# A change to a kernel

A Trainium2 kernel in Tile for eight cores. Each change is traced through the code before it is run; then its result is given, and at the end why.

## The inputs

From the reference program:

~~~python
kernel_name = 'mk_seq_postln_d1_jaxref_r8_f17f9a'
~~~

The reference program's inputs, by name, type and shape, before any split over the cores:

~~~text
L0_attn_x: bfloat16 [1, 1024, 512]
L0_attn_wq: bfloat16 [512, 4096]
L0_attn_wk: bfloat16 [512, 1024]
L0_attn_wv: bfloat16 [512, 1024]
L0_attn_wo: bfloat16 [4096, 512]
L0_ffn_ln_w: bfloat16 [512]
L0_ffn_gate_w: bfloat16 [1792, 512]
L0_ffn_up_w: bfloat16 [1792, 512]
L0_ffn_down_w: bfloat16 [512, 1792]
~~~

## The kernel

This version passes the check below.

~~~python
import numpy as np
import ml_dtypes
import concourse.bass as bass
from concourse import mybir
from concourse.libnrt import PhysicalAddress, get_dma_mask_from_physical
BF = mybir.dt.bfloat16
F32 = mybir.dt.float32
ALU = mybir.AluOpType
ACTF = mybir.ActivationFunctionType
ET = mybir.EngineType
T, HID, HD, NH = 1024, 512, 128, 4
GROUPS = [list(range(8))]
IT = 112
RMS_EPS = 1e-5
LN_EPS = 1e-5
SCALE = float(1.0 / np.sqrt(HD))
RL_LO, RL_HI = float(np.exp(-60.0)), float(np.exp(40.0))
T0 = (5, 0)
NT = (3, 5)
M = (48, 80)
def input_shard_spec():
    c = ("core_a", "core_b", "hbm")
    return {
        "L0_attn_wq": (None, c),
        "L0_attn_wk": (None, c),
        "L0_attn_wv": (None, c),
        "L0_ffn_ln_w": (c,),
        "L0_ffn_gate_w": (None, c),
        "L0_ffn_up_w": (None, c),
        "L0_ffn_down_w": (None, c),
    }
def _rank0(arm):
    k = int(arm) % 128
    for dst in range(k - k % 8, k - k % 8 + 8):
        pa = PhysicalAddress.from_phys(dst, node_id=arm.node_id_4)
        if pa.to_logical() == arm.logical - arm.logical % 8:
            return pa, get_dma_mask_from_physical(k, dst)
def _rope_tables():
    THETA, FACTOR, HI_FF, LO_FF, ORIG_MAX = (500000.0, 8.0, 4.0, 1.0, 1024)
    inv = 1.0 / THETA ** (np.arange(0, HD, 2, dtype=np.float64) / HD)
    wavelen = 2.0 * np.pi / inv
    low_wl = ORIG_MAX / LO_FF
    high_wl = ORIG_MAX / HI_FF
    smooth = (ORIG_MAX / wavelen - LO_FF) / (HI_FF - LO_FF)
    scaled = np.where(wavelen > low_wl, inv / FACTOR, inv)
    mid = (wavelen <= low_wl) & (wavelen >= high_wl)
    scaled = np.where(mid, (1 - smooth) * inv / FACTOR + smooth * inv, scaled)
    inv = scaled.astype(np.float32)
    pos = np.arange(T, dtype=np.float32)
    fr = pos[:, None] * inv[None, :]
    emb = np.concatenate([fr, fr], axis=-1)
    return np.cos(emb).T.copy(), np.sin(emb).T.copy()
def kernel(tc, ins, outs):
    nc = tc.nc
    out = outs[0]
    x = ins["L0_attn_x"]
    cos_np, sin_np = _rope_tables()
    sin_np[64:128] *= -1.0
    tab = nc.inline_tensor(
        np.concatenate([cos_np, sin_np], axis=1).astype(ml_dtypes.bfloat16), name="ropetab"
    )
    with (
        tc.sbuf_pool(name="w", bufs=1) as wp,
        tc.sbuf_pool(name="pt", bufs=4) as pp,
        tc.sbuf_pool(name="tmp", bufs=2) as tp,
        tc.psum_pool(name="ps_s", bufs=2) as ps_s,
        tc.psum_pool(name="ps_o", bufs=2) as ps_o,
        tc.psum_pool(name="ps_m", bufs=2) as ps_m,
    ):
        warm = wp.tile([128, 512], BF, name="warm")
        nc.vector.memset(warm[:], 0.0)
        warm2 = wp.tile([128, 1], BF, name="warm2")
        ident_t = wp.tile([128, 128], BF, name="ident")
        ident = ident_t[:]
        mask_t = wp.tile([128, 128], BF, name="mask")
        mask = mask_t[:]
        x_sb = wp.tile([128, 2880], BF, name="x_sb")
        xs = x_sb[:, 0:2048].rearrange("p (t h) -> p t h", t=4)
        xo = wp.tile([128, 256], BF, name="xo")
        xoT = wp.tile([128, 2, 128], BF, name="xoT")
        wq = wp.tile([128, 4, 512], BF, name="wq")
        wk = wp.tile([128, 4, 128], BF, name="wk")
        wv = wp.tile([128, 4, 128], BF, name="wv")
        wo = wp.tile([128, 32, 512], BF, name="wo")
        tabs = wp.tile([128, 2, T], BF, name="tabs")
        gw = wp.tile([128, 7, 128], BF, name="gw")
        uw = wp.tile([128, 7, 128], BF, name="uw", tag="gu")
        dw = wp.tile([128, 4, 2 * IT], BF, name="dw")
        lnw = wp.tile([128, 1], BF, name="lnw")
        xres = [wp.tile([80, HID], BF, name=f"xres{c}") for c in range(2)]
        z0 = wp.tile([80, HID], BF, name="z0")
        nx0 = wp.tile([128, HID], BF, name="nx0")
        aoT0 = wp.tile([128, 4, 80], BF, name="aoT0")
        nc.gpsimd.memset(ident, 1.0)
        nc.gpsimd.affine_select(
            ident, ident, pattern=[[1, 128]], compare_op=ALU.is_equal, fill=0.0, base=0, channel_multiplier=-1
        )
        nc.gpsimd.memset(mask, 1.0)
        nc.gpsimd.affine_select(
            mask, mask, pattern=[[1, 128]], compare_op=ALU.is_ge, fill=0.0, base=0, channel_multiplier=-1
        )
        slab = wp.tile([128, 2, 7, 128], BF, name="slab")
        wall = wp.tile([128, 8, 1792], BF, name="wall")
        dwall = wp.tile([128, 7, 1024], BF, name="dwall")
        send = [wp.tile([128, NT[c], NH, 128], BF, name=f"send{c}") for c in (0, 1)]
        recv_t = [wp.tile([(128, 80)[c], 8, HID], BF, name=f"recv{c}") for c in (0, 1)]
        recv = [recv_t[c][0 : M[c]] for c in (0, 1)]
        nc.vector.memset(recv_t[0][:], 0.0)
        res = [wp.tile([M[c], HID], BF, name=f"res{c}") for c in range(2)]
        gat_t = wp.tile([128, 7, HID], BF, name="gat")
        gat = [gat_t[80:128], gat_t[0:80]]
        cnt = wp.tile([1, 16], BF, name="cnt")
        cnts = wp.tile([1, 8, 16], BF, name="cnts")
        rls = wp.tile([128, NH, 8], F32, name="rls")
        bad = wp.tile([128, 32], F32, name="bad")
        badc = wp.tile([128, 1], BF, name="badc")
        ones = wp.tile([128, 80], BF, name="ones")
        flag_f = wp.tile([1, 1], F32, name="flag_f")
        flag = wp.tile([1, 1], mybir.dt.int32, name="flag")
        nc.gpsimd.memset(ones[:], 1.0)
        nc.gpsimd.memset(cnt[:], 0.0)
        eps = wp.tile([80, 1], F32, name="eps")
        nc.gpsimd.memset(eps[:], LN_EPS)
        mhalf = wp.tile([80, 1], F32, name="mhalf")
        nc.gpsimd.memset(mhalf[:], -0.5)
        lnwc = wp.tile([128, 1], F32, name="lnwc")
        v1 = wp.tile([128, 8, 129], BF, name="v1")
        nc.gpsimd.memset(v1[:, :, 128:129], 1.0)
        xTa = wp.tile([128, 4, 512], BF, name="xTa")
        xTb = wp.tile([128, 8, 256], BF, name="xTb")
        xTbv = xTb[:].rearrange("p (t a) (j c) -> p t a j c", a=2, j=2)
        kq = wp.tile([128, 1 + NH, T], BF, name="kq")
        aTv = lambda v: v.rearrange("p (k m) -> p k m", k=8)
        xaf, xbf = xTa[:].rearrange("p a b -> p (a b)"), xTb[:].rearrange("p a b -> p (a b)")
        aT = [
            [aTv(xbf[:, 384 * g : 384 * g + 384]) for g in range(4)],
            [aTv(xaf[:, 640 * g : 640 * g + 640]) for g in range(3)] + [aTv(x_sb[:, 2240:2880])],
        ]
        hTs = [x_sb[:, 1120 * c : 1120 * c + 1120].rearrange("p (n m) -> p n m", n=14) for c in (0, 1)]
        dwp = gw[:].rearrange("p a b -> p (a b)").rearrange("p (k n i) -> p k n i", k=4, n=14)
        shared = [xTb[:], wall[:], dwall[:], cnts[:], gat[0], gat[1]] + recv
        cx = {}
        with (
            tc.collective(replica_groups=GROUPS, shared_outs=shared, sems=8) as cc,
            tc.manual_schedule(engines={ET.PE, ET.SP, ET.Activation}),
        ):
            cx["cc"], cx["sems"] = cc, cc.sems
            xv = x[0].rearrange("(t p) h -> p t h", p=128)
            tabv = tab[:, :].rearrange("p (c t) -> p c t", c=2)
            def load_x(eng, t, n=1):
                eng.dma_start(out=xs[:, t : t + n, :], in_=xv[:, t : t + n, :])
            load_x(nc.sync, 0)
            load_x(nc.scalar, 1)
            load_x(nc.sync, 2)
            load_x(nc.scalar, 3)
            def load_w(eng, wt, key, n0, n1):
                eng.dma_start(
                    out=wt[:].rearrange("p (a j) n -> p a j n", a=2)[:, :, :, n0:n1],
                    in_=ins[key].rearrange("(a p j) n -> p a j n", a=2, j=2)[:, :, :, n0:n1],
                )
            load_w(nc.sync, wk, "L0_attn_wk", 0, 128)
            pid = nc.sync.partition_id()
            nc.sync.dma_start(
                out=xo[:],
                in_=x[0, 512:1024]
                .rearrange("(t p) (a c) -> t p a c", p=128, a=2)[bass.ds(pid // 2, 1), :, bass.ds(pid % 2, 1), :]
                .rearrange("t p a c -> p (t a c)"),
            )
            for a in range(2):
                nc.scalar.dma_start(
                    out=wq[:, 2 * a : 2 * a + 2].rearrange("p j n -> p (j n)"),
                    in_=ins["L0_attn_wq"].rearrange("(a p j) n -> a p (j n)", a=2, j=2)[a],
                )
            nc.sync.dma_start(out=tabs[:, :, 0:512], in_=tabv[:, :, 0:512])
            load_w(nc.sync, wv, "L0_attn_wv", 0, 128)
            nc.sync.dma_start(out=tabs[:, :, 512:1024], in_=tabv[:, :, 512:1024])
            def zeros():
                for t in (xres[0], z0, nx0, aoT0):
                    nc.gpsimd.memset(t[:], 0.0)
            def zero_gat():
                for arm in tc.SwitchCoreId([ET.Pool]):
                    if arm.logical % 8:
                        nc.gpsimd.memset(gat_t[:], 0.0)
            def load_gu():
                for b in range(2):
                    nc.sync.dma_start(
                        out=lnw[64 * b : 64 * b + 64, :], in_=ins["L0_ffn_ln_w"].rearrange("(p o) -> p o", o=1)
                    )
                nc.gpsimd.tensor_scalar_mul(lnwc[:], lnw[:], float((1.0 + RMS_EPS) ** -0.5))
                for wt, key in ((gw, "L0_ffn_gate_w"), (uw, "L0_ffn_up_w")):
                    nc.sync.dma_start(
                        out=wt[:].rearrange("p j c -> p (j c)"),
                        in_=ins[key].rearrange("(p n) h -> p (n h)", p=128),
                    )
            def load_dw():
                nc.sync.dma_start(out=dw[:], in_=ins["L0_ffn_down_w"].rearrange("(k p) n -> p k n", p=128))
            def load_rest():
                xr = x[0].rearrange("(m r) h -> m r h", r=8)
                for c in (1, 0):
                    nc.sync.dma_start(
                        out=xres[c][0 : M[c]],
                        in_=xr[16 * T0[c] : 16 * T0[c] + M[c], bass.ds(pid, 1), :].rearrange("m r h -> m (r h)"),
                    )
                wov = ins["L0_attn_wo"].rearrange("(k p) n -> p k n", p=128)
                for i in range(2):
                    nc.sync.dma_start(out=wo[:, 16 * i : 16 * i + 16], in_=wov[:, 16 * i : 16 * i + 16])
            nc.scalar.activation(warm2[:], warm[:, 0:1], ACTF.Exp)
            pw = ps_m.tile([128, 512], F32, name="psm")
            for _ in range(4):
                nc.tensor.matmul(pw[:], warm[:, 0:128], warm[:], start=True, stop=True)
            st = {}
            def xtr(t):
                pool, name = ((ps_s, "pss"), (ps_m, "psm"))[t // 2]
                pt = pool.tile([128, 4, 128], BF, name=name)
                for k in range(4):
                    c = 256 * (k // 2)
                    nc.tensor.transpose(pt[:, k, :], xs[:, t, c + k % 2 : c + 256 : 2], ident)
                nc.vector.tensor_copy(xTa[:, :, bass.ts(t, 128)], pt[:])
            def share_x():
                pt = ps_s.tile([128, 2, 128], BF, name="pss")
                for j in range(2):
                    nc.tensor.transpose(pt[:, j, :], xo[:, j:256:2], ident)
                nc.scalar.copy(xoT[:], pt[:])
                nc.scalar.copy(lnw[:], xoT[:, 0, 0:1])
                cc, sem = cx["cc"], cx["sems"][7]
                inc = cc.remote_dma_broadcast_einops(
                    xTb[:], xoT[:].rearrange("p j c -> p (j c)"), remote_sem=sem, repeat="R p f -> S p R f"
                )
                cc.wait_inc(sem, inc, acquire=[xTb[:]])
            def proj_rope(units, psum, pool_t1=False, defer=False, own=False):
                pool, name = psum
                raw, t1, t2 = (
                    tp.tile([128, 1, 512], BF, name=n + "o", bufs=1) if own else tp.tile([128, 2, 512], BF, name=n)
                    for n in ("raw", "t1", "t2")
                )
                for b, (ii, hf) in enumerate(units):
                    ps = pool.tile([128, 512], F32, name=name)
                    n = 256 if (ii, hf) == (0, 0) else 512
                    for o in range(0, 512, n):
                        for k in range(4):
                            w = wk[:, k, :] if ii == 0 else wq[:, k, 128 * ii - 128 : 128 * ii]
                            if hf:
                                nc.tensor.matmul(
                                    ps[:].rearrange("p (t c) -> p t c", t=4), w, xTbv[:, :, k // 2, k % 2, :],
                                    start=k == 0, stop=k == 3,
                                )
                            else:
                                nc.tensor.matmul(
                                    ps[:, o : o + n], w, xTa[:, k, o : o + n], start=k == 0, stop=k == 3
                                )
                    if (ii, hf) == (1, 0):
                        share_x()
                    cos, sin = (tabs[:, a, bass.ts(hf, 512)] for a in range(2))
                    nc.scalar.copy(raw[:, b], ps[:])
                    (nc.gpsimd if pool_t1 else nc.vector).tensor_mul(t1[:, b], raw[:, b], cos)
                    def rest(b=b, ii=ii, hf=hf, sin=sin):
                        nc.vector.tensor_mul(t2[0:64, b], raw[64:128, b], sin[64:128])
                        nc.vector.tensor_mul(t2[64:128, b], raw[0:64, b], sin[0:64])
                        nc.vector.tensor_add(kq[:, ii, bass.ts(hf, 512)], t1[:, b], t2[:, b])
                    if not (defer and b == len(units) - 1):
                        rest()
                return rest
            def vproj(g):
                pv = ps_m.tile([128, 4, 128], F32, name="psm")
                for t in range(4):
                    for k in range(4):
                        nc.tensor.matmul(
                            pv[:, t, :], xTbv[:, t, k // 2, k % 2, :] if g else xTa[:, k, bass.ts(t, 128)], wv[:, k, :], start=k == 0, stop=k == 3
                        )
                nc.scalar.copy(v1[:, 4 * g : 4 * g + 4, 0:128], pv[:])
            def slab_gu(wi, wt):
                pt = ps_m.tile([128, 7, 128], BF, name="psm")
                for j in range(7):
                    nc.tensor.transpose(pt[:, j, :], wt[:, j, :], ident)
                nc.vector.tensor_scalar(slab[:, wi], pt[:], lnwc[:], None, op0=ALU.mult)
            def permute_d():
                nc.vector.tensor_copy(dwp.rearrange("p k n i -> p k i n"), dw[:].rearrange("p k (i n) -> p k i n", n=14))
            def slab_d():
                dslab = wp.tile([IT, 1024], BF, name="dslab", tag="gu")
                pt = ps_m.tile([IT, 2, 512], BF, name="psm")
                for a in range(2):
                    for k in range(4):
                        nc.tensor.transpose(
                            pt[:, a, bass.ts(k, 128)],
                            dwp[:, k, 7 * a : 7 * a + 7, :].rearrange("p n i -> p (n i)"), ident,
                        )
                nc.vector.tensor_copy(dslab[:], pt[:].rearrange("p a b -> p (a b)"))
                return dslab
            def gather(dst, src, sem):
                cc = cx["cc"]
                inc = cc.remote_dma_broadcast_einops(
                    dst, src.rearrange_multi_partition("(n i) c -> n i c", i=16), remote_sem=sem,
                    repeat="R n i c -> S (R i) n c",
                )
                cc.wait_inc(sem, inc, acquire=[dst])
            PLAN = {
                1: (
                    ([(0, 0, 0, 0, 4), (1, 0, 1, 1, 3)], (0, 4, 2)),
                    (
                        [(0, 0, 2, 2, 2), (0, 2, 3, 3, 1), (0, 3, 0, 4, 1)]
                        + [(1, 0, 4, 4, 1), (1, 1, 1, 4, 1), (1, 2, 2, 4, 1), (1, 3, 3, 4, 1)],
                        (0, 2, 3),
                    ),
                ),
                0: (
                    ([(0, 0, 0, 5, 3), (1, 0, 1, 5, 3)], None),
                    ([(0, 0, 2, 5, 3), (1, 0, 3, 5, 3)], None),
                    ([(0, 0, 4, 5, 3), (1, 0, 5, 5, 3)], (3, 1, 1)),
                    ([(0, 0, 6, 6, 2), (0, 2, 7, 7, 1)], (0, 2, 2)),
                ),
            }
            def s_group(c, h, g):
                if g == 0:
                    st[c, h] = dict(P=pp.tile([128, 2816], BF, name="P"), at={}, tot=0)
                d = st[c, h]
                blocks, diag = PLAN[c][g]
                ps = ps_s.tile([128, 2, 512], F32, name="pss")
                n0 = sum(b[4] for b in blocks if b[0] == 0)
                n1 = sum(b[4] for b in blocks if b[0] == 1)
                for bank, o, j, t, n in blocks:
                    nc.tensor.matmul(
                        ps[:, bank, 128 * o : 128 * (o + n)], kq[:, 0, bass.ts(j, 128)],
                        kq[:, 1 + h, 128 * t : 128 * (t + n)], start=True, stop=True,
                    )
                    for i in range(n):
                        d["at"][j, t + i] = d["tot"] + 128 * (n0 * bank + o + i)
                dst = d["P"][:, d["tot"] : d["tot"] + 128 * (n0 + n1)]
                if n0 == n1:
                    dst, src = dst.rearrange("p (b q) -> p b q", b=2), ps[:, :, 0 : 128 * n0]
                else:
                    src = ps[:].rearrange("p a b -> p (a b)")[:, 0 : 128 * (n0 + n1)]
                nc.scalar.activation(dst, src, ACTF.Exp, scale=SCALE)
                if diag:
                    o, step, n = diag
                    o = d["tot"] + 128 * o
                    blk = d["P"][:, o : o + 128 * step * n].rearrange("p (b q) -> p b q", b=n)[:, :, 0:128]
                    nc.vector.tensor_mul(blk, blk, mask.unsqueeze(1).to_broadcast([128, n, 128]))
                d["tot"] += 128 * (n0 + n1)
            def av(c, h, ts, psum=(ps_o, "pso")):
                d = st[c, h]
                n, t0 = len(ts), ts[0]
                po = psum[0].tile([128, 3, 129], F32, name=psum[1])
                for i, ti in enumerate(ts):
                    t = T0[c] + ti
                    for j in range(t + 1):
                        o = d["at"][j, t]
                        nc.tensor.matmul(po[:, i, :], d["P"][:, o : o + 128], v1[:, j, :], start=j == 0, stop=j == t)
                rl = rls[:, h, T0[c] + t0 : T0[c] + t0 + n]
                nc.vector.reciprocal(rl, po[:, 0:n, 128])
                nc.vector.tensor_mul(
                    send[c][:, t0 : t0 + n, h, :], po[:, 0:n, 0:128], rl.unsqueeze(2).to_broadcast([128, n, 128])
                )
            def exchange(c):
                cc, sem = cx["cc"], cx["sems"][1 + c]
                inc = cc.remote_dma_broadcast_einops(
                    recv[c], send[c][:].rearrange("p t h d -> p t (h d)"), remote_sem=sem,
                    rearrange="R (a S) t c -> S (t a) R c",
                )
                cc.wait_inc(sem, inc, acquire=[recv[c]])
            def ln_stats(halves, m):
                s6 = tp.tile([80, 2, 6], F32, name="s6")
                for i in range(2):
                    nc.vector.bn_stats(s6[0:m, i], halves[i])
                mv = tp.tile([80, 2], F32, name="mv")
                nc.vector.bn_aggr(mv[0:m], s6[0:m])
                return mv
            def ln_scale(mv, m, rms, pool_nb=False):
                rs = tp.tile([80, 1], F32, name=f"rs{rms}")
                eps = LN_EPS * RMS_EPS / (1.0 + RMS_EPS) if rms else LN_EPS
                vv = tp.tile([80, 1], F32, name=f"vv{rms}")
                nc.vector.tensor_scalar_add(vv[0:m], mv[0:m, 1:2], eps)
                nc.gpsimd.tensor_tensor(rs[0:m], vv[0:m], mhalf[0:m], op=ALU.pow)
                nb = tp.tile([80, 1], F32, name=f"nb{rms}")
                if pool_nb:
                    nc.gpsimd.tensor_scalar(nb[0:m], rs[0:m], mv[0:m, 0:1], -1.0, op0=ALU.mult, op1=ALU.mult)
                else:
                    nc.vector.scalar_tensor_tensor(
                        nb[0:m], rs[0:m], -1.0, mv[0:m, 0:1], op0=ALU.mult, op1=ALU.mult
                    )
                return rs, nb
            def ln_apply(dst, halves, mv, rs, nb, m, both, perm=False):
                for i in (1, 0):
                    d, src = dst[:, bass.ts(i, 256)], halves[i]
                    if perm:
                        d = dst.rearrange("m (k x) -> m k x", k=4)[:, :, 64 * i : 64 * i + 64]
                        d = d.rearrange("m k (r i) -> m k r i", r=4)
                        src = src.rearrange("m (r k i) -> m k r i", k=4, r=4)
                    if i == 0 and both:
                        nc.vector.tensor_scalar(d, src, mv[0:m, 0:1], rs[0:m], op0=ALU.subtract, op1=ALU.mult)
                    else:
                        nc.scalar.activation(d, src, ACTF.Identity, scale=rs[0:m], bias=nb[0:m])
            fs = [{}, {}]
            def tr(c, g, psum=(ps_m, "psm"), copy=nc.vector.tensor_copy):
                m = M[c]
                pt = psum[0].tile([128, 8, m], BF, name=psum[1])
                for i in range(8):
                    k = 8 * g + i
                    nc.tensor.transpose(
                        pt[:, i, :], recv_t[c][:, k // 4, bass.ts(k % 4, 128)], ident[0 : (128, 80)[c], 0:m]
                    )
                copy(aT[c][g], pt[:])
            def oproj(c, g, part=False, ks=range(8)):
                m = M[c]
                if g == 0 and "py" not in fs[c]:
                    fs[c]["py"] = ps_m.tile([128, 4, 128], F32, name="psm")
                    for hc in range(4):
                        nc.tensor.matmul(
                            fs[c]["py"][:, hc, 0:m], xres[c][:, bass.ts(hc, 128)], ident[0:80, 0:m], start=hc == 0,
                            stop=False, skip_group_check=True,
                        )
                    if part:
                        return
                py = fs[c]["py"]
                for k in [8 * g + k for k in ks]:
                    for hc in range(4):
                        nc.tensor.matmul(
                            py[:, hc, 0:m], wo[:, k, bass.ts(hc, 128)], aT[c][g][:, k % 8, :], start=False,
                            stop=k == 31 and hc == 3, skip_group_check=True,
                        )
                if g == 3:
                    yT = aoT0 if c == 0 else tp.tile([128, 4, 80], BF, name="aoT", bufs=1)
                    for b in (0, 2) if c == 1 else (0,):
                        e = b + 2 if c == 1 else 4
                        nc.vector.tensor_copy(yT[:, b:e, 0:m], py[:, b:e, 0:m])
                    fs[c]["aoT"] = yT
            def transpose_rows(halves, yT, m):
                for i in range(len(halves)):
                    for b in range(2):
                        nc.tensor.matmul(
                            halves[i][:, bass.ts(b, 128)], yT[:, 2 * i + b, 0:m], ident, start=b == 0, stop=b == 1,
                            skip_group_check=True,
                        )
            def resid(c):
                m = M[c]
                tiles = [ps_o.tile([128, 256], F32, name="pso")[:] for i in range(2)]
                transpose_rows([t[0:80] for t in tiles], fs[c]["aoT"], 80)
                halves = [t[0:m] for t in tiles]
                mv = ln_stats(halves, m)
                fs[c].update(halves=halves, mv=mv)
                scale(c, "rms")
            def scale(c, what):
                fs[c][what] = ln_scale(fs[c]["mv"], M[c], int(what == "rms"), True)
            def apply(c, what):
                m, f = M[c], fs[c]
                t = {"z": z0, "nx": nx0}[what] if c == 0 else tp.tile([80, HID], BF, name=what, bufs=1)
                rs, nb = f["rms" if what == "nx" else "ln"]
                ln_apply(t[0:m], f["halves"], f["mv"], rs, nb, m, what == "nx", what == "nx")
                f[what] = t
            def nxtr(c):
                m = M[c]
                K = (128, 80)[c]
                pt = ps_m.tile([128, 4, 128], BF, name="psm")
                for k in range(4):
                    nc.tensor.transpose(pt[:, k, 0:m], fs[c]["nx"][0:K, bass.ts(k, 128)], ident[0:K, 0:m])
                nxT = tp.tile([128, 4, 80], BF, name="nxT")
                nc.vector.tensor_copy(nxT[:, :, 0:m], pt[:, :, 0:m])
                fs[c]["nxT"] = nxT
                fs[c]["hT"] = hTs[c]
            def gateup(c, q):
                m = M[c]
                n = min(4, 14 - 4 * q)
                nxT, hT = fs[c]["nxT"], fs[c]["hT"]
                if c == 1:
                    pg_t = ps_s.tile([128, 2, 512], F32, name="pss")
                else:
                    pool, name = ((ps_s, "pss"), (ps_o, "pso"))[q // 2]
                    pg_t = pool.tile([128, 2, 192], F32, name=name)
                for i in range(n):
                    for w in range(2):
                        for k in range(4):
                            b, o = (4 * q + i) % 2, 896 * w + 128 * ((4 * q + i) // 2)
                            nc.tensor.matmul(
                                pg_t[:, w, i * m : i * m + m], wall[:, 4 * b + k, o : o + 128], nxT[:, k, 0:m],
                                start=k == 0, stop=k == 3,
                            )
                g, u = pg_t[:, 0, 0 : n * m], pg_t[:, 1, 0 : n * m]
                th = tp.tile([128, 320], F32, name="th", bufs=4)
                nc.scalar.activation(th[:, 0 : n * m], g, ACTF.Silu)
                nc.vector.tensor_mul(
                    hT[:, 4 * q : 4 * q + n, 0:m],
                    th[:, 0 : n * m].rearrange("p (a b) -> p a b", a=n),
                    u.rearrange("p (a b) -> p a b", a=n),
                )
            def down(c, f, ns=range(14), hcs=None):
                m = M[c]
                cols = range(4) if f is None else (2 * f, 2 * f + 1)
                hcs = hcs or cols
                if ns[0] == 0:
                    pool, name = ((ps_s, "pss"), (ps_m, "psm"))[c]
                    pd_t = pool.tile([128, 4, 128], F32, name=name)
                    fs[c]["pd", f] = pd = {hc: pd_t[:, i, 0:m] for i, hc in enumerate(cols)}
                    if f == 1:
                        pd[3] = ps_o.tile([128, 128], F32, name="pso")[:, 0:m]
                    fs[c]["pd_t", f] = pd_t
                    for hc in cols:
                        nc.tensor.matmul(
                            pd[hc], fs[c]["z"][0:80, bass.ts(hc, 128)], ident[0:80, 0:m],
                            start=f == 1 or hc == cols[0], stop=False, skip_group_check=True,
                        )
                pd = fs[c]["pd", f]
                for n in ns:
                    for hc in hcs:
                        o = 512 * (n // 7) + 128 * hc
                        nc.tensor.matmul(
                            pd[hc], dwall[:, n % 7, o : o + 128], fs[c]["hT"][:, n, 0:m],
                            start=False, stop=n == 13 and (f == 1 or hc == cols[-1]), skip_group_check=True,
                        )
                if ns[-1] == 13:
                    if ("yT", f) not in fs[c] or hcs[0] == cols[0]:
                        fs[c]["yT", f] = tp.tile(
                            [128, len(cols), 80 if f is None else m], BF, name="yT" if f is None else f"yT{f}", bufs=1
                        )
                    yT = fs[c]["yT", f]
                    if f == 1:
                        nc.vector.tensor_copy(yT[:, hcs[0] - 2, 0:m], pd[hcs[0]])
                    else:
                        nc.vector.tensor_copy(yT[:, :, 0:m], fs[c]["pd_t", f][:, 0 : len(cols), 0:m])
            def back(c):
                m = M[c]
                halves = fs[c]["out"] = []
                for i in range(2):
                    pf_t = ps_m.tile([128, 256], F32, name="psm")
                    halves.append(pf_t[0:m, :])
                transpose_rows(halves, fs[c]["yT", None], m)
                fs[c]["mv"] = ln_stats(halves, m)
            def back_half(c, f):
                m = M[c]
                if f == 0:
                    fs[c].update(out=[], s6=tp.tile([80, 2, 6], F32, name="s6"))
                pool, name = ((ps_o, "pso"), (ps_m, "psm"))[f]
                pf_t = pool.tile([128, 256], F32, name=name)
                pf = pf_t[0:m, :]
                fs[c]["out"].append(pf)
                transpose_rows([pf], fs[c]["yT", f], m)
                s6 = fs[c]["s6"]
                nc.vector.bn_stats(s6[0:m, f], pf)
                if f == 1:
                    mv = tp.tile([80, 2], F32, name="mv")
                    nc.vector.bn_aggr(mv[0:m], s6[0:m])
                    fs[c]["mv"] = mv
            def finish(c, scale=None):
                m, mv, halves = M[c], fs[c]["mv"], fs[c]["out"]
                if c == 1:
                    rs, nb = scale or ln_scale(mv, m, 0)
                else:
                    rs = tp.tile([80, 1], F32, name="rs0")
                    nc.scalar.activation(rs[0:m], mv[0:m, 1:2], ACTF.Sqrt, bias=eps[0:m])
                    nc.vector.reciprocal(rs[0:m], rs[0:m])
                    nb = tp.tile([80, 1], F32, name="nb0")
                    nc.vector.scalar_tensor_tensor(
                        nb[0:m], rs[0:m], -1.0, mv[0:m, 0:1], op0=ALU.mult, op1=ALU.mult
                    )
                ln_apply(res[c][:, 0:HID], halves, mv, rs, nb, m, True)
                cc, sem = cx["cc"], cx["sems"][3 + c]
                for arm in tc.SwitchCoreId([ET.Pool]):
                    pa, mask = _rank0(arm)
                    r = arm.logical % 8
                    if r:
                        cc.remote_dma(
                            gat[c][:, r - 1, :], res[c][:], remote_sem=sem, pid=pa.pnc, routing_id=pa.rid,
                            dma_engine_mask=mask,
                        )
                    else:
                        chip = int(arm) % 128 - int(arm) % 8
                        me = int(arm) % 128
                        inc = sum(
                            get_dma_mask_from_physical(k, me).bit_count() for k in range(chip, chip + 8) if k != me
                        )
                        cc.wait_inc(sem, inc, acquire=[gat[c]])
            def store(c):
                ov = out[0].rearrange("(m r) h -> m r h", r=8)
                ov = ov[16 * T0[c] : 16 * T0[c] + M[c]]
                nc.sync.dma_start(out=ov[:, 0, :], in_=res[c][:])
                nc.sync.dma_start(out=ov[:, 1:8, :], in_=gat[c])
            def count_bad():
                r = rls[:].rearrange("p a b -> p (a b)")
                nc.vector.tensor_scalar(bad[:], r, RL_LO, None, op0=ALU.is_ge)
                nc.vector.scalar_tensor_tensor(bad[:], r, RL_HI, bad[:], op0=ALU.is_le, op1=ALU.mult)
                nc.vector.tensor_scalar(bad[:], bad[:], -1.0, 1.0, op0=ALU.mult, op1=ALU.add)
                with nc.allow_low_precision("a count: only whether it is zero matters"):
                    nc.vector.tensor_reduce(badc[:], bad[:], op=ALU.add, axis=mybir.AxisListType.X)
            def share_bad():
                pb = ps_o.tile([80, 1], F32, name="pso")
                nc.tensor.matmul(pb[:], ones[:], badc[:], start=True, stop=True)
                nc.vector.tensor_copy(cnt[:, 0:1], pb[0:1])
                cc, sem = cx["cc"], cx["sems"][6]
                inc = cc.remote_dma_broadcast_einops(cnts[:], cnt[:], remote_sem=sem, repeat="R p c -> S p R c")
                cc.wait_inc(sem, inc, acquire=[cnts[:]])
            def any_bad():
                nc.vector.tensor_reduce(
                    flag_f[:], cnts[:, :, 0:1], op=ALU.add, axis=mybir.AxisListType.XY
                )
                nc.vector.tensor_scalar(flag_f[:], flag_f[:], 0.5, None, op0=ALU.is_ge)
                nc.vector.tensor_copy(flag[:], flag_f[:])
            def safe_attention(c, h):
                for ti in range(NT[c]):
                    t = T0[c] + ti
                    w = 128 * (t + 1)
                    ps = ps_s.tile([128, 2, 512], F32, name="pss")
                    for b in range((w + 511) // 512):
                        n = min(512, w - 512 * b)
                        nc.tensor.matmul(
                            ps[:, b, 0:n], kq[:, 1 + h, bass.ts(t, 128)], kq[:, 0, 512 * b : 512 * b + n],
                            start=True, stop=True,
                        )
                    sc = wq[:].rearrange("p a b -> p (a b)").bitcast(F32)
                    nc.scalar.copy(sc[:, 0:w], ps[:].rearrange("p a b -> p (a b)")[:, 0:w])
                    nc.gpsimd.affine_select(
                        sc[:, 128 * t : w], sc[:, 128 * t : w], pattern=[[-1, 128]], compare_op=ALU.is_ge,
                        fill=-3e38, base=0, channel_multiplier=1,
                    )
                    mx = tp.tile([128, 1], F32, name="mx")
                    nc.vector.tensor_reduce(mx[:], sc[:, 0:w], op=ALU.max, axis=mybir.AxisListType.X)
                    nc.vector.tensor_scalar_mul(mx[:], mx[:], -SCALE)
                    P = pp.tile([128, 2816], BF, name="P")
                    l = tp.tile([128, 1], F32, name="l")
                    nc.scalar.activation(
                        P[:, 0:w], sc[:, 0:w], ACTF.Exp, scale=SCALE, bias=mx[:], accum_out=l[:]
                    )
                    nc.vector.reciprocal(l[:], l[:])
                    nc.vector.tensor_scalar_mul(P[:, 0:w], P[:, 0:w], l[:])
                    pt = ps_m.tile([128, T], BF, name="psm")
                    for j in range(t + 1):
                        nc.tensor.transpose(pt[:, bass.ts(j, 128)], P[:, bass.ts(j, 128)], ident)
                    nc.vector.tensor_copy(P[:, 1024 : 1024 + w], pt[:, 0:w])
                    po = ps_o.tile([128, 128], F32, name="pso")
                    for j in range(t + 1):
                        nc.tensor.matmul(
                            po[:], P[:, 1024 + 128 * j : 1152 + 128 * j], v1[:, j, 0:128], start=j == 0, stop=j == t
                        )
                    nc.scalar.copy(send[c][:, ti, h, :], po[:])
            for t in range(4):
                xtr(t)
            O, Mm, S = (ps_o, "pso"), (ps_m, "psm"), (ps_s, "pss")
            proj_rope(((0, 0), (1, 0)), O)
            proj_rope(((2, 0), (3, 0)), Mm)
            zeros()
            load_gu()
            load_dw()
            vproj(0)
            rope4 = proj_rope(((4, 0),), O, True, True, True)
            s_group(1, 0, 0)
            load_rest()
            proj_rope(((0, 1), (1, 1)), O, True)
            s_group(1, 1, 0)
            proj_rope(((2, 1), (3, 1)), Mm, True)
            s_group(1, 2, 0)
            rope4()
            rope4 = proj_rope(((4, 1),), O, True, True, True)
            s_group(1, 0, 1)
            av(1, 0, (0, 1))
            vproj(1)
            s_group(1, 3, 0)
            av(1, 1, (0, 1))
            rope4()
            s_group(1, 1, 1)
            av(1, 2, (0, 1), Mm)
            av(1, 0, (2, 3, 4))
            s_group(1, 2, 1)
            av(1, 3, (0, 1), Mm)
            av(1, 1, (2, 3, 4))
            s_group(1, 3, 1)
            s_group(0, 0, 0)
            av(1, 2, (2, 3, 4))
            s_group(0, 0, 1)
            av(1, 3, (2, 3, 4))
            exchange(1)
            s_group(0, 0, 2)
            slab_gu(0, gw)
            permute_d()
            s_group(0, 0, 3)
            slab_gu(1, uw)
            gather(wall[:], slab[:].rearrange("p w j c -> p (w j c)"), cx["sems"][0])
            zero_gat()
            fill = {
                (1, 0): [(tr, 0)], (1, 1): [(tr, 1)], (1, 2): [(oproj, 0)], (1, 3): [(tr, 2)],
                (2, 1): [(tr, 3)],
            }
            for h in range(NH - 1):
                for g in range(4):
                    s_group(0, h + 1, g)
                    if g == 1:
                        av(0, h, (0, 1))
                    if g == 3:
                        av(0, h, (2,))
                    for f, a in fill.get((h, g), ()):
                        f(1, a)
                    if (h, g) == (0, 3):
                        dslab = slab_d()
            nc.scalar.activation(warm2[:], st[0, 3]["P"][:, 2687:2688], ACTF.Silu)
            oproj(1, 1, ks=range(3))
            av(0, 3, (0, 1))
            av(0, 3, (2,))
            exchange(0)
            with tc.manual_schedule(engines={ET.DVE, ET.Pool}):
                count_bad()
                oproj(1, 1, ks=range(3, 8))
                oproj(1, 2)
                share_bad()
                gather(dwall[:], dslab[:], cx["sems"][5])
                oproj(1, 3)
                tr(0, 0, S, nc.scalar.copy)
                tr(0, 1, S, nc.scalar.copy)
                oproj(0, 0, True)
                resid(1)
                oproj(0, 0)
                tr(0, 2, S)
                tr(0, 3, S)
                apply(1, "nx")
                scale(1, "ln")
                apply(1, "z")
                oproj(0, 1)
                oproj(0, 2)
                nxtr(1)
                oproj(0, 3)
                gateup(1, 0)
                resid(0)
                scale(0, "ln")
                gateup(1, 1)
                apply(0, "nx")
                gateup(1, 2)
                gateup(1, 3)
                apply(0, "z")
                down(1, None, range(7))
                nxtr(0)
                down(1, None, range(7, 14))
                gateup(0, 0)
                back(1)
                gateup(0, 1)
                fin = ln_scale(fs[1]["mv"], M[1], 0, True)
                gateup(0, 2)
                gateup(0, 3)
                finish(1, fin)
                nc.scalar.activation(warm2[:], warm[:, 0:1], ACTF.Sqrt)
                down(0, 0, range(8))
                down(0, 1, range(4))
                down(0, 0, range(8, 14))
                down(0, 1, range(4, 14), (2,))
                down(0, 1, range(4, 14), (3,))
                back_half(0, 0)
                back_half(0, 1)
                finish(0)
            any_bad()
            store(1)
            store(0)
        redo = nc.values_load(flag[:], min_val=0, max_val=1)
        with tc.If(redo != 0):
            with tc.collective(replica_groups=GROUPS, shared_outs=shared[4:], sems=4) as cc:
                cx["cc"], cx["sems"] = cc, [None] + list(cc.sems)
                for c in (1, 0):
                    for h in range(NH):
                        safe_attention(c, h)
                    exchange(c)
                for c in (1, 0):
                    fs[c].pop("py")
                    for g in range(4):
                        tr(c, g, S)
                        oproj(c, g)
                    resid(c)
                    scale(c, "ln")
                    apply(c, "nx")
                    apply(c, "z")
                    nxtr(c)
                    for q in range(4):
                        gateup(c, q)
                    down(c, None)
                    back(c)
                    finish(c)
                    store(c)
~~~

## The check

Each version is built for the chip and then run in the instruction-level simulator with its race detector on. The run must end, and the outputs must be finite and agree with the reference within bounds. A version can fail by a data race, a semaphore race, a deadlock, NaN or inf, wrong values, a read of memory that it has not written, or a refusal by the build. The simulator fills memory that was never written with NaN and refuses most reads of bytes that still belong to an earlier tile. Tile gives a tile its slot at its first write; tiles of one tag take their slots in the order in which the code first writes them, while other ready work may be reordered; a deadlock over slots is found when the kernel is built.

## Change 1, to the kernel above

~~~diff
--- before.py
+++ after.py
@@ -14,6 +14,7 @@
 RMS_EPS = 1e-5
 LN_EPS = 1e-5
 SCALE = float(1.0 / np.sqrt(HD))
+GROUP_ROWS = (((1, 4), (4, 8)), ((1, 8),))
 RL_LO, RL_HI = float(np.exp(-60.0)), float(np.exp(40.0))
 T0 = (5, 0)
 NT = (3, 5)
@@ -141,7 +142,7 @@
         shared = [xTb[:], wall[:], dwall[:], cnts[:], gat[0], gat[1]] + recv
         cx = {}
         with (
-            tc.collective(replica_groups=GROUPS, shared_outs=shared, sems=8) as cc,
+            tc.collective(replica_groups=GROUPS, shared_outs=shared, sems=9) as cc,
             tc.manual_schedule(engines={ET.PE, ET.SP, ET.Activation}),
         ):
             cx["cc"], cx["sems"] = cc, cc.sems
@@ -551,27 +552,33 @@
                         nb[0:m], rs[0:m], -1.0, mv[0:m, 0:1], op0=ALU.mult, op1=ALU.mult
                     )
                 ln_apply(res[c][:, 0:HID], halves, mv, rs, nb, m, True)
-                cc, sem = cx["cc"], cx["sems"][3 + c]
+                cc = cx["cc"]
+                sems = (cx["sems"][3 + c], cx["sems"][8] if c == 0 else cx["sems"][3 + c])
                 for arm in tc.SwitchCoreId([ET.Pool]):
                     pa, mask = _rank0(arm)
                     r = arm.logical % 8
                     if r:
                         cc.remote_dma(
-                            gat[c][:, r - 1, :], res[c][:], remote_sem=sem, pid=pa.pnc, routing_id=pa.rid,
+                            gat[c][:, r - 1, :], res[c][:], remote_sem=sems[r // 4], pid=pa.pnc, routing_id=pa.rid,
                             dma_engine_mask=mask,
                         )
                     else:
                         chip = int(arm) % 128 - int(arm) % 8
                         me = int(arm) % 128
-                        inc = sum(
-                            get_dma_mask_from_physical(k, me).bit_count() for k in range(chip, chip + 8) if k != me
-                        )
-                        cc.wait_inc(sem, inc, acquire=[gat[c]])
+                        for lo, hi in GROUP_ROWS[c]:
+                            inc = sum(
+                                get_dma_mask_from_physical(k, me).bit_count()
+                                for k in range(chip, chip + 8)
+                                if lo <= PhysicalAddress.from_phys(k, node_id=arm.node_id_4).to_logical() % 8 < hi
+                            )
+                            cc.wait_inc(sems[lo // 4], inc, acquire=[gat[c][:, lo - 1 : hi - 1, :]])
             def store(c):
                 ov = out[0].rearrange("(m r) h -> m r h", r=8)
                 ov = ov[16 * T0[c] : 16 * T0[c] + M[c]]
                 nc.sync.dma_start(out=ov[:, 0, :], in_=res[c][:])
-                nc.sync.dma_start(out=ov[:, 1:8, :], in_=gat[c])
+                for lo, hi in GROUP_ROWS[c]:
+                    eng = nc.sync if lo < 4 else nc.scalar
+                    eng.dma_start(out=ov[:, lo:hi, :], in_=gat[c][:, lo - 1 : hi - 1, :])
             def count_bad():
                 r = rls[:].rearrange("p a b -> p (a b)")
                 nc.vector.tensor_scalar(bad[:], r, RL_LO, None, op0=ALU.is_ge)
@@ -745,8 +752,8 @@
             store(0)
         redo = nc.values_load(flag[:], min_val=0, max_val=1)
         with tc.If(redo != 0):
-            with tc.collective(replica_groups=GROUPS, shared_outs=shared[4:], sems=4) as cc:
-                cx["cc"], cx["sems"] = cc, [None] + list(cc.sems)
+            with tc.collective(replica_groups=GROUPS, shared_outs=shared[4:], sems=5) as cc:
+                cx["cc"], cx["sems"] = cc, [None, *cc.sems[:4], None, None, None, cc.sems[4]]
                 for c in (1, 0):
                     for h in range(NH):
                         safe_attention(c, h)
~~~

### Trace

1. The diff, hunk by hunk.
 - `GROUP_ROWS = (((1, 4), (4, 8)), ((1, 8),))`: row ranges per chunk, two for c=0 and one for c=1.
 - The first collective goes from `sems=8` to `sems=9`, so indices are 0 to 8.
 - `finish`: one `sem` becomes the pair `sems`. The sender picks `sems[r // 4]`. Rank 0 waits once per range and acquires a slice of `gat[c]`.
 - `store`: the `gat[c]` DMA is split per range. A range with `lo >= 4` goes to `nc.scalar`.
 - The second collective goes from `sems=4` to `sems=5`, with a re-laid list in `cx["sems"]`.

2. Semaphore indices in the first collective. In use are 0 (gather of `wall`), 1 and 2 (`exchange`), 3 and 4 (`finish`), 5 (`dwall`), 6 (`share_bad`) and 7 (`share_x`). Index 8 is new and is the last of nine, so it is in range and no other transfer uses it. For c=0 the pair is (sems[3], sems[8]); for c=1 it is (sems[4], sems[4]). Against the 256 hardware semaphores on the core, of which some are reserved, one more is small.

3. Which semaphore does each sender raise, and which does rank 0 wait on? For c=0: r=1 gives 1//4=0, so sems[3]; r=3 gives 0, so sems[3]; r=4 gives 1, so sems[8]; r=7 gives 1, so sems[8]. The waits use `sems[lo // 4]`: lo=1 gives sems[3] and lo=4 gives sems[8]. Ranges 1..3 and 4..7 match the sender sets exactly. For c=1, r=1..7 all raise sems[4], and the only wait is lo=1 on sems[4]. No sender raises a semaphore that rank 0 leaves out.

4. Are the wait amounts right? A sender uses `mask` from `_rank0`, which is `get_dma_mask_from_physical(k, dst)` with k its own physical number and dst that of rank 0. The receiver sums `get_dma_mask_from_physical(k, me).bit_count()` with the same two arguments. The old sum took all k != me. The new one filters with `lo <= ...to_logical() % 8 < hi`. For k == me the receiver has `r == 0`, and lo is at least 1, so it is excluded without the `k != me` test.

5. Could the filter classify a core differently from its own `r = arm.logical % 8`? `_rank0` calls `PhysicalAddress.from_phys(dst, node_id=arm.node_id_4)` and compares `pa.to_logical()` with `arm.logical - arm.logical % 8`, so `to_logical()` is on the same scale as `arm.logical`, and the physical numbers k and dst are both `int(arm) % 128` values. Every arm finds its base inside its own physical chip; eight logical numbers share one base and a chip has eight cores, so the chip holds exactly one block, with residues 0 to 7 once each. The c=0 sums therefore cover three and four senders, the c=1 sum all seven. Each wait equals the total increments on its semaphore, so no wait can be met by a partial landing and none can starve.

6. Does each acquire cover what its semaphore proves? Sender r writes `gat[c][:, r - 1, :]`. Range (1,4) acquires `[:, 0:3, :]`, the rows of r=1,2,3. Range (4,8) acquires `[:, 3:7, :]`, the rows of r=4..7. Range (1,8) acquires `[:, 0:7, :]`, the whole tile of seven. Nothing is acquired under another group's semaphore. The code of `wait_inc` is not printed; a slice of a shared output is already accepted as the target of `remote_dma`, and nothing printed asks the acquire to name a whole entry of `shared`.

7. The stores, by shape. For c=0, `ov` has 48 rows m (`16 * T0[0]` = 80, `M[0]` = 48). DMA one: `ov[:, 0, :]` from `res[0]`, [48,512]. DMA two: `ov[:, 1:4, :]` from `gat[0][:, 0:3, :]`, both [48,3,512], on sync. DMA three: `ov[:, 4:8, :]` from `gat[0][:, 3:7, :]`, both [48,4,512], on scalar. Rows 0, 1..3 and 4..7 are disjoint and cover all eight. For c=1 the single range gives `ov[:, 1:8, :]` from seven rows on sync, identical to before. Partitions come from dim 0 alone (80 to 127), with later dims inside a row, which the skill's DMA rules require.

8. Is the scalar DMA ordered after the data? It moved to another issuing engine, so no order with the sync DMAs may be assumed. None is needed: their destinations are disjoint. Its source needs the Pool wait on sems[8], which acquires exactly `[:, 3:7, :]`, so Tile sees a Pool access before the ACT read. On ranks 1 to 7 the bytes come from `nc.gpsimd.memset(gat_t[:], 0.0)`, long before; all seven rows on both partition ranges are written, so nothing unwritten is read.

9. Can the ACT queue stall something? ACT is in the outer `manual_schedule`, so it keeps written order. `store(1)` issues nothing on scalar. `store(0)` is the last call in that block, after the two activations of `finish(0)`, so no later ACT instruction there sits behind the wait. Pool on rank 0 now waits sems[3] and then sems[8]; remote senders do not depend on rank 0's progress past that point, so the two waits close in either arrival order.

10. The redo branch. `[None, *cc.sems[:4], None, None, None, cc.sems[4]]` has nine entries: 1..4 hold the four old ones, 8 holds the fifth. `exchange` uses 1 and 2, `finish(1)` uses 4, `finish(0)` uses 3 and 8. No `None` is reached, and each is waited on once. Its `shared[4:]` still holds both `gat` parts. A second write of `out` rows 4..7 from ACT overlaps only the earlier scalar store, a tracked dependency on the same DRAM rows; the earlier sync stores had the same overlap and could not lean on queue order either.

11. Leftover names: `sem` is no longer read anywhere in `finish`; `mask` and `pa` are still set in the arm. No tile is added, so there is no space question.

12. Weighing: no count, index or slice is off. The riskiest new access is the scalar DMA reading `gat[0][:, 3:7, :]` on rank 0; `cc.wait_inc(sems[lo // 4], inc, acquire=[gat[c][:, lo - 1 : hi - 1, :]])` with lo=4 closes it. What remains open is only how the unprinted collective treats a partial acquire. The forecast is a pass.

Verdict before the run: it passes the check (chance of passing: 88 in 100).

### Result

The version passed the check.

## Why change 1 passed

A near version failed with a semaphore race:

~~~text
concourse.bass_interp.WorkerRaceCondition: Worker process crashed during simulation: 1 (exit code 1)
Worker 1 raised bass_rust.SemaphoreRace: Pool (I-9673) waits for semaphore $104 collective_3_88 >= 24, which can be met part-way through core 3 (I-2594) (incremented it to 16), core 1 (I-2592) (incremented it to 32): on hardware the wait may pass before all of it has landed.
~~~

From that version to this one:

~~~diff
--- before.py
+++ after.py
@@ -568,5 +568,7 @@
                         for lo, hi in GROUP_ROWS[c]:
                             inc = sum(
-                                get_dma_mask_from_physical(k, me).bit_count() for k in range(chip + lo, chip + hi)
+                                get_dma_mask_from_physical(k, me).bit_count()
+                                for k in range(chip, chip + 8)
+                                if lo <= PhysicalAddress.from_phys(k, node_id=arm.node_id_4).to_logical() % 8 < hi
                             )
                             cc.wait_inc(sems[lo // 4], inc, acquire=[gat[c][:, lo - 1 : hi - 1, :]])
~~~

The riskiest place is rank 0's expected count. Senders choose a semaphore by logical rank, `sems[r // 4]`, while the count sums `get_dma_mask_from_physical(k, me).bit_count()` over physical k. Each sum must therefore select by logical rank, and `to_logical() % 8 < hi` does so.

The near version took `range(chip + lo, chip + hi)`, a physical slice. Its message shows a wait for 24 on `collective_3_88` (likely `sems[3]`). Core 3 brought the count to 16 and core 1 to 32, so 24 falls inside the second transfer's 16. Two raising cores alone bring the count past 24, and the two versions differ only in the cores summed, so the cores counted were not exactly the cores that raised it. The exact mapping and the masks behind 24 are not printed.

The kernel before the change put all seven senders on one semaphore per chunk and summed every `k != me`, so numbering could not matter. In the passing version c=1 still sums all seven on one semaphore.

The deciding rule comes from the message and the skill's DMA page: an intermediate semaphore value does not say which bytes have landed, so the awaited count must be the full sum of exactly the senders that raise that semaphore, unless the increments left out are ordered after the wait or after the increments it counts, and nothing printed orders the senders here. By default `wait_inc` only declares the count. The stores read `gat[c][:, lo - 1 : hi - 1, :]`, the slices declared, and wait themselves.

The trace in hindsight. The forecast was right; step 5, with 3 and 4, decided it. Step 8's "needs the Pool wait on sems[8]" is false: by default the call executes nothing, and the later reader of the acquired slice, here the scalar DMA, waits for the count. Step 9's "Pool on rank 0 now waits sems[3] and then sems[8]" is false for the same reason; no engine is held there. The near message's Pool instruction I-9673 is not identified by the printed code. Step 8 also left out that readers after the join wait for the largest announced total, which the join pads on the other arms. Steps 6 and 12 rested on the unprinted `wait_inc`; the pass settles the partial acquire for the simulator, and chip behaviour is not run.

To carry over. When one remote semaphore is split among groups of senders, check that the receiver's sum selects cores by the same numbering, logical or physical, that the senders use to choose the semaphore, since mask bit counts may differ by pair.
